# A change to a kernel

A Trainium2 kernel in raw Bass. Each change is traced through the code before it is run; then its result is given, and at the end why.

## The inputs

From the reference program:

~~~python
kernel_name = 'mk_conv_seq_d2_conv_nhwc768_r4_d220d0'
~~~

The reference program's inputs, by name, type and shape:

~~~text
x: float32 [4, 16, 16, 192]
L0_conv_ln1_g: float32 [192]
L0_conv_ln1_b: float32 [192]
L0_conv_qkv_w: float32 [192, 576]
L0_conv_qkv_b: float32 [576]
L0_conv_proj_w: float32 [192, 192]
L0_conv_proj_b: float32 [192]
L0_conv_rel_pos_h: float32 [27, 16]
L0_conv_rel_pos_w: float32 [27, 16]
L0_conv_ln2_g: float32 [192]
L0_conv_ln2_b: float32 [192]
L0_conv_fc1_w: float32 [192, 768]
L0_conv_fc1_b: float32 [768]
L0_conv_fc2_w: float32 [768, 192]
L0_conv_fc2_b: float32 [192]
L1_conv_w1: float32 [2, 8, 24, 24]
L1_conv_b1: float32 [2, 8, 24]
L1_conv_w2: float32 [2, 8, 24, 24]
L1_conv_b2: float32 [2, 8, 24]
~~~

## The kernel

This version passes the check below. Parts that the changes do not touch are left out, as marked.

~~~python
from contextlib import ExitStack
import concourse.bass as bass
from concourse import mybir
import numpy as np
F32 = mybir.dt.float32
F32R = mybir.dt.float32r
ALU = mybir.AluOpType
ACT = mybir.ActivationFunctionType
AX = mybir.AxisListType
B, H, W, C = 4, 16, 16, 192
NH, HD, WS = 12, 16, 14
MLP = 768
EPS = 1e-6
CF = C // 2
NT = B * H * W // 128
HH = NH // 2
WIN = WS * WS
HWIN = WIN // 2
GC = B * WIN
QB, QR, QN = GC, GC + 128, GC + 256
PADB = (WS - 2) * WS
PADR = WS * (WS - 2) + (WS - 2) * 2
KB, KPB = GC, GC + 112
KR = KPB + PADB
KPR = KR + 128
KN = KPR + PADR
BIG = 1e30
NB = 8
BS = C // NB
SHRINK = 0.01
NW = 9
CAS = C + 1
# ... lines 33 to 37 left out
    def key(col, kh, kw):
        for part in range(2):
            k[64 + 4 * kh + part, col] = HD ** 0.5
            k[66 + 4 * kw + part, col] = HD ** 0.5
# ... lines 42 to 114 left out
def bank_order():
    count, place = [0] * 8, {}
    def add(key, bank):
        place[key] = (bank, count[bank])
        count[bank] += 1
    turn = [0]
    def rotate(keys):
        for key in keys:
            add(key, turn[0] % 8)
            turn[0] += 1
# ... lines 125 to 133 left out
        for u in range(6):
            add(("S", h, u), (0, 1, 7)[(6 * h + u) % 3])
            add(("E", h, u), (2, 3, 5)[(6 * h + u) % 3])
        add(("pvg", h), 4)
    for n in range(1, NH + 4):
        if n <= NH:
            add(("mx", n - 1), 6)
        if n >= 5 and n % 2 == 1:
            add(("pvw", n // 2 - 2), 6)
    add("f1c", 7)
    for n in range(2):
        for u in range(2):
            add(("eT", u, n), u)
    add(("wT", 0), 0)
    turn[0] = 1
    rotate([("wT", 1), ("eT", 0, 2), ("eT", 1, 2)])
    rotate([("oT", f, bp) for bp in (2, 0, 1) for f in range(2)])
    rotate([("pr", n) for n in range(4)])
    rotate(["w2T", "b2w", "w2p"])
    rotate([("mT", 0, f) for f in range(2)])
    rotate([("f1", 0, m) for m in range(5)])
    rotate([("mT", 1, f) for f in range(2)])
    rotate([("f1", 0, 5)] + [("f1", 1, m) for m in range(6)])
    rotate([("f2", n) for n in range(4)])
    rotate([("fa", n, f) for n in range(4) for f in (1, 0)])
    rotate([("fb", n) for n in range(4)])
    rotate([("fc", f, p) for f in range(2) for p in range(2)])
    rotate([("m1", f, p) for p in range(3) for f in range(2)])
# ... lines 162 to 166 left out
def build(nc, a):
    place = bank_order()
    ctx = ExitStack()
    with ctx:
        def sb(name, shape, dt=F32):
            return ctx.enter_context(nc.sbuf_tensor(name, shape, dt))
        def sem(name):
            return ctx.enter_context(nc.semaphore(name))
        bank = [ctx.enter_context(nc.psum_tensor(f"bank{i}", [128, 512], F32)) for i in range(8)]
        bank_full = [sem(f"bank_full{i}") for i in range(8)]
        bank_free = [sem(f"bank_free{i}") for i in range(8)]
        def ps(key):
            return bank[place[key][0]]
        def filled(key):
            return bank_full[place[key][0]]
        def emptied(key):
            return bank_free[place[key][0]]
        def is_full(key):
            return bank_full[place[key][0]], place[key][1] + 1
        def is_read(key):
            return bank_free[place[key][0]], place[key][1] + 1
        def is_free(key):
            return bank_free[place[key][0]], place[key][1]
        first = sb("first", [128, 128 + 4 + 6])
# ... lines 191 to 194 left out
        ln2 = sb("ln2", [CF, 2, 2])
# ... lines 196 to 198 left out
        f1b = sb("f1b", [128, 6])
        gelu_warm = sb("gelu_warm", [128, 1])
        f1s = sb("f1s", [128, 6])
# ... lines 202 to 209 left out
        with ExitStack() as early:
            wqkv = early.enter_context(nc.sbuf_tensor("wqkv", [CF, 2, 3 * C], F32))
            early.enter_context(nc.sbuf_tensor("beside_wqkv", [CF, 2 * MLP - 6 * C], F32))
            wf1_raw = early.enter_context(nc.sbuf_tensor("wf1_raw", [CF, 2, MLP], F32))
        wf1 = sb("wf1", [CF, 2, 2, MLP], F32R)
        wf2 = sb("wf2", [128, 6, C])
        half4 = sb("half4", [CF, NB // 2])
        w12 = sb("w12", [CF, 2, 2, 2, BS])
        b1c = sb("b1c", [CF, 2, 2])
        b20c = sb("b20c", [CF, 2])
        b2r = sb("b2r", [128, 2, C])
        NOP, NOK, OWN = 6, 6, 5
        Q_STEPS = [(0, 0), (0, 1), (0, 2)]
        K_STEPS = [(0, 3), (0, 4), (0, 5)]
        R_STEPS = [(1, 2), (1, 3), (1, 4), (1, 5)]
        W_STEPS = [(8, 3), (9, 3), (10, 3), (11, 3)]
        B_STEPS = [(NH, 3), (NH + 1, 1), (NH + 1, 3), (NH + 2, 0), (NH + 2, 3)]
        E_LAG = 18
        negmax = sb("negmax", [128, 2, 16])
        negmax2 = sb("negmax2", [128, 2, 2, 2, 8])
        maxt = sb("maxt", [32, 2, 128], F32R)
        def raw(t):
            return t.bitcast(F32)
        ARENA = 32512
        QF_AT = 8 * QN + 4 * QN + 4 * KN + 2 * WS * 84
        with ExitStack() as last:
            last.enter_context(nc.sbuf_tensor("ahead_of_last", [128, QF_AT], F32))
            q_last = last.enter_context(nc.sbuf_tensor("q_last", [128, QN], F32R))
            k_last = last.enter_context(nc.sbuf_tensor("k_last", [128, KN], F32R))
        arena = sb("arena", [128, ARENA])
        with ExitStack() as scores:
            qop = scores.enter_context(nc.sbuf_tensor("qop", [128, OWN, QN], F32R))
            kop = scores.enter_context(nc.sbuf_tensor("kop", [128, OWN, KN], F32R))
        with ExitStack() as mlp:
            h2t = mlp.enter_context(nc.sbuf_tensor("h2t", [CF, 2, 2, 1024], F32R))
        later = sb("later", [128, OWN * QN + OWN * KN])
        def layout(*items, at=0):
            views = []
            for rows, dims, dt in items:
                n = int(np.prod(dims))
                v = arena[0:rows, at:at + n]
                if dt is not F32:
                    v = v.bitcast(dt)
                names = "abcdefg"[:len(dims)]
                if len(dims) > 1:
                    v = v.rearrange(f"p ({' '.join(names)}) -> p {' '.join(names)}",
                                    **{names[i]: dims[i] for i in range(len(dims))})
                views.append(v)
                at += n
            assert at <= ARENA, at
            return views
# ... lines 261 to 283 left out
        def edges(h):
            return (pwb2, pwr2) if h % 3 == 2 else (pwb[:, h % 3], pwr[:, h % 3])
        def qo(h):
            return qop[:, h % NOP] if h % NOP < OWN else q_last[:, :]
        def ko(h):
            return kop[:, h % NOK] if h % NOK < OWN else k_last[:, :]
        xn_at = vaug_at + 11 * NH * 32
        xn = arena[:, xn_at:xn_at + NT * C].rearrange("p (t c) -> p t c", t=NT)
        qw = arena[0:CF, xn_at:xn_at + 1024]
        rows_at = xn_at + NT * C
        rows_k = arena[64:128, rows_at:rows_at + KN]
        rows_q = arena[96:128, 0:QN]
        x1_at = 2 * MLP + 2 * 1024
        gl_at = x1_at + 3 * NT * C
        on, onw, rden, rdenw = layout(
            (HWIN, (2, B, C), F32),
            (128, (2, C), F32),
            (HWIN, (2, NH, B), F32),
            (128, (NH, 2), F32), at=gl_at + 6 * 1024)
        ot, x1, x1b, x1n, gl = layout(
            (CF, (2, 1024), F32),
            (128, (NT, C), F32),
# ... lines 306 to 321 left out
        def over(at, rows, a, b):
            return later[0:rows, at:at + a * b].rearrange("p (a b) -> p a b", a=a)
# ... lines 324 to 340 left out
        small_in = sem("small_in")
        weights_in = sem("weights_in")
        relw_in = [sem(f"relw_in{i}") for i in range(2)]
        wqkv_in = sem("wqkv_in")
        bv_in = sem("bv_in")
        rows_in = sem("rows_in")
        late_in = sem("late_in")
        wf1_in = sem("wf1_in")
        wf1_high = sem("wf1_high")
        wf1_scaled = sem("wf1_scaled")
        wf1_split = sem("wf1_split")
        h2_high = sem("h2_high")
        tables_in = sem("tables_in")
        qrows_set = sem("qrows_set")
        qrows_copied = sem("qrows_copied")
        krows_set = [sem(f"krows_set{i}") for i in range(NOK)]
        set_up = sem("set_up")
        zeros_set = sem("zeros_set")
        ones_set = sem("ones_set")
# ... lines 360 to 405 left out
        GROUPS = [(0, 2 * WIN), (2 * WIN, 4 * WIN), (GC, QN)]
        def win(t, piece, b0, nb):
            if piece == "G":
                return t[:, b0 * WIN:(b0 + nb) * WIN].rearrange("p (b h w) -> p b h w", b=nb, h=WS)
            if piece == "B":
                return t[:, QB + b0 * 28:QB + (b0 + nb) * 28].rearrange("p (b h w) -> p b h w", b=nb, h=2)
            return t[:, QR + b0 * 32:QR + (b0 + nb) * 32].rearrange("p (b h w) -> p b h w", b=nb, h=H)
        def nat(t, piece, nb):
            v = t.rearrange("p (b h w) -> p b h w", b=nb, h=H)
            return {"G": v[:, :, 0:WS, 0:WS], "B": v[:, :, WS:H, 0:WS], "R": v[:, :, :, WS:W]}[piece]
# ... lines 416 to 432 left out
        def q_rows(h, part):
            f, j = h // HH, h % HH
            src = q2[j:j + HH * (HD - 1) + 1:HH, f, part, None, :].to_broadcast([HD, 2, QN])
            return raw(qo(h)[32 * part:32 * part + 32]), raw(src)
# ... lines 437 to 460 left out
            def load_maxima(h):
                sp.wait_ge(*is_read(("mx", h)))
                sp.dma_start(raw(qo(h)[126:128, 0:GC]), raw(maxt[0:16, h % 2, 0:HWIN])).then_inc(maxg_loaded[h % 2], 16)
                sp.dma_start(raw(qo(h)[126:128, QB:QN]), raw(maxt[16:32:4, h % 2])).then_inc(maxw_loaded[h % 2], 16)
# ... lines 465 to 484 left out
        def _(pool):
# ... lines 486 to 492 left out
            def scales(ln, t0, n):
                nc.gpsimd.tensor_tensor(rstd[:, ln, t0:t0 + n], veps[:, ln, t0:t0 + n], mhalf[:, 0:n],
                                        ALU.pow).then_inc(rstd_done, 1)
# ... lines 496 to 500 left out
            def halves(row):
                return row.rearrange("n o -> (n o)").rearrange("(f p) -> p f", p=CF)
# ... lines 503 to 521 left out
            def pad_k(f):
                pool.wait_ge(*is_read(("k", f, 2)))
                for at, n in ((KPB + 16, PADB - 16), (KPR, PADR)):
                    nc.gpsimd.tensor_copy(k2[:, f, :, at:at + n],
                                          k2[:, f, :, KPB:KPB + 1].to_broadcast([CF, 2, n])).then_inc(k_padded, 1)
# ... lines 527 to 545 left out
            for f in range(2):
                for j in range(HH):
# ... lines 548 to 565 left out
                    if h == OWN - 1:
                        for c in range(2):
                            pool.dma_start(wf1_raw[:, c], a["fc1_w"][CF * c:CF * c + CF, :]).then_inc(wf1_in, 16)
                        for dst, src in later_inputs[12:]:
                            pool.dma_start(dst, src, allow_slow_non_contiguous=True).then_inc(late_in, 16)
                    if h + 1 < NH:
                        load_k(h + 1)
                    if h < 2:
                        pool.wait_ge(k_padded, 2)
                        pool.wait_ge(krows_set[2 + h], 1)
                        nc.gpsimd.tensor_copy(kop[64:128, 3 + h], rows_k).then_inc(krows_set[3 + h], 1)
                    if h == OWN - 1:
                        pool.wait_ge(krows_set[4], 1)
                        pad_k(1)
            for i in range(NOP):
                pool.wait_ge(r_loaded[i], 16 * len(range(i, HH, NOP)))
            for h in range(NH - NOK, NH):
                pool.wait_ge(k_loaded[h % NOK], 32 * (h // NOK + 1))
            pool.wait_ge(late_in, 15 * 16)
            for t in range(NT):
                nc.gpsimd.tensor_tensor(xt[:, t], xt[:, t], pb[:], ALU.add).then_inc(xpb_done, 1)
            nc.gpsimd.tensor_tensor(wsum[:, 0], w12[:, 1, 0], w12[:, 1, 1], ALU.add).then_inc(wsum_done, 1)
            nc.gpsimd.tensor_tensor(wsum[:, 1], w12[:, 1, 0], w12[:, 1, 1], ALU.subtract).then_inc(wsum_done, 1)
            pool.wait_ge(wsum_done, 2)
            for i in range(2):
                for x in range(2):
                    nc.gpsimd.tensor_tensor(
                        wbd[:, i, x].rearrange("p f (n o) -> p f n o", n=NB // 2),
                        (w12[:, 0, x] if i == 0 else wsum[:, x])[:, :, None].to_broadcast([CF, 2, NB // 2, BS]),
                        half4[:, None, :, None].to_broadcast([CF, 2, NB // 2, BS]), ALU.mult).then_inc(wbd_done, 1)
            pool.wait_ge(wbd_done, 4)
            nc.gpsimd.tensor_tensor(wps[:], wbd[:, 1, 0], wbd[:, 1, 1], ALU.add).then_inc(wps_done, 1)
            pool.wait_ge(*is_full("f1c"))
            pool.wait_ge(*is_full(("pvw", NH // 2 - 1)))
            for dst, name in stage_tables:
                pool.dma_start(dst, a[name]).then_inc(tables_in, 16)
            for c in range(2):
                pool.wait_ge(wf1_high, 2 * (c + 1))
                nc.gpsimd.tensor_tensor(wf1_raw[:, c], wf1_raw[:, c], ln2[:, c, 0:1].to_broadcast([CF, MLP]),
                                        ALU.mult).then_inc(wf1_scaled, 1)
            for c in range(2):
                pool.wait_ge(wf1_scaled, c + 1)
                nc.gpsimd.tensor_tensor(wf1[:, 1, c], wf1_raw[:, c], wf1[:, 0, c].bitcast(F32),
                                        ALU.subtract).then_inc(wf1_split, 1)
            nc.gpsimd.tensor_tensor(bsum, b2r[:, 0], b2r[:, 1], ALU.add).then_inc(bsum_done, 1)
            for i in range(2):
                pool.wait_ge(veps_done, 5 + i)
                scales(1, 4 * i, 4)
            for n in range(4):
                pool.wait_ge(*is_read(("pr", n)))
                for t in (2 * n, 2 * n + 1):
                    nc.gpsimd.tensor_tensor(x1b[:, t], x1[:, t], f2b[:], ALU.add).then_inc(x1b_done, 1)
        def grid_read(eng, f, bp, into):
            key = ("hT", bp, f)
            eng.wait_ge(*is_full(key))
            into(win(h1t[:, f], "G", 2 * bp, 2), nat(ps(key)[0:CF, :], "G", 2)).then_inc(h1_grid[f], 1)
        def edges_read(f, bp, into):
            key = ("hT", bp, f)
            into(win(h1t[:, f], "B", 2 * bp, 2), nat(ps(key)[0:CF, :], "B", 2))
            into(win(h1t[:, f], "R", 2 * bp, 2), nat(ps(key)[0:CF, :], "R", 2)).then_inc(emptied(key), 1)
        def outputs_read(eng, copy, f, bp):
            key = ("oT", f, bp)
            eng.wait_ge(*is_full(key))
            if bp < 2:
                ins = copy(nat(ot[:, f, 512 * bp:512 * bp + 512], "G", 2),
                           ps(key)[0:CF, 0:2 * WIN].rearrange("p (b h w) -> p b h w", b=2, h=WS))
            else:
                copy(nat(ot[:, f], "B", B), ps(key)[0:CF, 0:112].rearrange("p (b h w) -> p b h w", b=B, h=2))
                ins = copy(nat(ot[:, f], "R", B),
                           ps(key)[0:CF, 128:256].rearrange("p (b h w) -> p b h w", b=B, h=H))
            ins.then_inc(emptied(key), 1)
        def fa_places(n):
            return (lambda bank: bank[0:CF, 0:400].rearrange("p (t m) -> p t m", t=2)[:, :, 0:128]
                    .rearrange("p t (m h) -> p t m h", m=16),
                    lambda row: row.rearrange("p (m g) -> p m g", m=16)[:, :, 16 * n:16 * n + 16]
                    .rearrange("p m (t h) -> p t m h", t=2))
        def flipped(copy, n, f):
            src = ps(("fa", n, f))[0:CF, 0:400].rearrange("p (t m) -> p t m", t=2)
            dst = an[:, f].rearrange("p (v g) -> p v g", v=NW)[:, :, 16 * n:16 * n + 16]
            return copy(dst.rearrange("p v (t h) -> p t v h", t=2),
                        src[:, :, 128:200].rearrange("p t (v h) -> p t v h", v=NW))
        def ia_places(n):
            if n < 2:
                return (lambda bank: bank[0:CF, 0:448].rearrange("p (t m g) -> p t m g", t=2, m=16),
                        lambda row: row.rearrange("p (m g) -> p m g", m=16)[:, :, 28 * n:28 * n + 28]
                        .rearrange("p m (t g) -> p t m g", t=2))
            return (lambda bank: bank[0:CF, 0:128].rearrange("p (m g) -> p m g", m=16),
                    lambda row: row.rearrange("p (m g) -> p m g", m=16)[:, :, 56:64])
        def by_parity(key):
            return ps(key)[:, 0:2 * C].rearrange("p (j s k) -> p j s k", j=2, s=2)
        def interleaved(t):
            return t[:, :, 0:C].rearrange("p j (k s) -> p j s k", s=2)
        def ib_read(eng, copy, n):
            key = ("ib", n)
            eng.wait_ge(*is_full(key))
            dst = ibq[:, 2 * n:2 * n + 2]
            copy(interleaved(dst), by_parity(key))
            copy(dst[:, :, C:C + 1], by_parity(key)[:, :, 0, 0:1]).then_inc(emptied(key), 1)
        def k_places(key, f, g, part):
            c0, c1 = GROUPS[g]
            src = ps(key)[0:CF, 0:c1 - c0]
            if g < 2:
                return k2[:, f, part, c0:c1], src
            dst = k2[:, f, part, KB:KB + 2 * (KR - KB)].rearrange("p (g c) -> p g c", g=2)[:, :, 0:128]
            return dst, src.rearrange("p (g c) -> p g c", g=2)
# ... lines 671 to 673 left out
            def normalised_odd(i):
                t = 2 * i + 1
                act.wait_ge(nmr_done, i + 1)
                nc.scalar.activation(xn[:, t], xt[:, t], ACT.Identity, scale=rstd[:, 0, t:t + 1],
                                     bias=nmr[:, t:t + 1]).then_inc(xn_odd, 1)
            def scaled(f):
                return lambda dst, src: nc.scalar.activation(dst, src, ACT.Identity, scale=ln1[:, f, 0:1],
                                                             bias=ln1[:, f, 1:2])
# ... lines 682 to 692 left out
            def rel_high(f, axis, p):
                key = ("rel", f, axis, p)
                act.wait_ge(*is_full(key))
                for src, dst in rel_pieces(axis, ps(key)[0:84, :], p, relc[:, f, axis, 0]):
                    ins = nc.scalar.copy(dst, src)
                ins.then_inc(r_high, 1)
# ... lines 699 to 713 left out
            def k_high_part(f, g):
                key = ("k", f, g)
                act.wait_ge(*is_full(key))
                dst, src = k_places(key, f, g, 0)
                nc.scalar.activation(dst, src, ACT.Identity, bias=bqkv[:, 2 + f:3 + f]).then_inc(k_high, 1)
# ... lines 719 to 779 left out
            nc.scalar.copy(w2t.rearrange("p x f c -> p (x f c)"), ps("w2T")[0:CF, 0:4 * CF]).then_inc(emptied("w2T"), 1)
            act.wait_ge(late_in, 15 * 16)
            def h2_high_part(bp):
                for f in range(2):
                    key = ("mT", bp, f)
                    act.wait_ge(*is_full(key))
                    nc.scalar.copy(h2t[:, 0, f, 512 * bp:512 * bp + 512], ps(key)[0:CF, :]).then_inc(h2_high, 1)
# ... lines 787 to 806 left out
            def difference_kept(f, p):
                key, (c0, c1) = ("m1", f, p), ((0, 252), (252, 504), (504, 576))[p]
                act.wait_ge(*is_full(key))
                nc.scalar.copy(od[:, f, c0:c1], ps(key)[0:CF, 256:256 + c1 - c0]).then_inc(od_kept, 1)
            def mixed(f, p):
                c0, c1 = ((0, 252), (252, 504), (504, 576))[p]
                act.wait_ge(*is_read(("m1", f, p)))
                nc.scalar.activation(o1[:, :, f, c0:c1], o1[:, :, f, c0:c1], ACT.Relu).then_inc(o1_done, 1)
# ... lines 815 to 837 left out
        def _(dve):
            def pair_stats(ln, i, src):
                for t in (2 * i, 2 * i + 1):
                    ins = nc.vector.bn_stats(stats[:, ln, t], src[:, t])
                ins.then_inc(stats_done, 1)
            def means_and_variances(ln, t0, n):
                for t in range(t0, t0 + n):
                    ins = nc.vector.bn_aggr(mv[:, ln, t], stats[:, ln, t])
                ins.then_inc(mean_done, 1)
                means[0] += 1
                dve.wait_ge(mean_done, means[0])
                nc.vector.tensor_scalar(veps[:, ln, t0:t0 + n], mv[:, ln, t0:t0 + n, 1], EPS, None,
                                        ALU.add).then_inc(veps_done, 1)
            means = [0]
            nc.vector.memset(vaug[:, :, :, HD:2 * HD], 1.0).then_inc(ones_set, 1)
            def measured(i):
                dve.wait_ge(x_in[i], 16)
                pair_stats(0, i, xt)
                dve.wait_ge(stats_done, i + 1)
                means_and_variances(0, 2 * i, 2)
            def normalised_even(i):
                t = 2 * i
                dve.wait_ge(rstd_done, i + 1)
                nc.vector.scalar_tensor_tensor(nmr[:, t:t + 2], mv[:, 0, t:t + 2, 0], -1.0, rstd[:, 0, t:t + 2],
                                               ALU.mult, ALU.mult).then_inc(nmr_done, 1)
                nc.vector.tensor_scalar(xn[:, t], xt[:, t], mv[:, 0, t, 0:1], rstd[:, 0, t:t + 1], ALU.subtract,
                                        ALU.mult).then_inc(xn_even, 1)
# ... lines 865 to 869 left out
            def scaled(dst, src):
                return nc.vector.tensor_scalar(dst, src, ln1[:, 1, 0:1], ln1[:, 1, 1:2], ALU.mult, ALU.add)
# ... lines 872 to 874 left out
            def rel_low(f, axis, p):
                key = ("rel", f, axis, p)
                dve.wait_ge(r_high, 4 * f + 2 * axis + p + 1)
                part = ps(key)[0:84, :]
                for (src, low), (_, high) in zip(rel_pieces(axis, part, p, relc[:, f, axis, 1]),
                                                 rel_pieces(axis, part, p, relc[:, f, axis, 0])):
                    ins = nc.vector.tensor_tensor(low, src, high.bitcast(F32), ALU.subtract)
                ins.then_inc(emptied(key), 1)
            def q_low(f, g):
                key, (c0, c1) = ("q", f, g), GROUPS[g]
                dve.wait_ge(q_high, 3 * f + g + 1)
                nc.vector.scalar_tensor_tensor(q2[:, f, 1, c0:c1], ps(key)[0:CF, 0:c1 - c0], bqkv[:, f:f + 1],
                                               q2[:, f, 0, c0:c1].bitcast(F32), ALU.add,
                                               ALU.subtract).then_inc(emptied(key), 1)
            def turned(f):
                dve.wait_ge(q_high, 3 * (f + 1))
                nc.vector.tensor_copy(qw.rearrange("p (w b h) -> p b h w", w=W, b=B),
                                      qf[:, f].rearrange("p (b h w) -> p b h w", b=B, h=H)).then_inc(q_turned, 1)
            def k_low(f, g):
                key = ("k", f, g)
                dve.wait_ge(k_high, 3 * f + g + 1)
                dst, src = k_places(key, f, g, 1)
                high, _ = k_places(key, f, g, 0)
                nc.vector.scalar_tensor_tensor(dst, src, bqkv[:, 2 + f:3 + f], high.bitcast(F32), ALU.add,
                                               ALU.subtract).then_inc(emptied(key), 1)
# ... lines 900 to 902 left out
            def values(n):
                key = ("v", n)
                dve.wait_ge(*is_full(key))
                rows, tiles = (HWIN, 2) if n < 4 else ((112, 1), (128, 1))[n - 4]
                t = 2 * n if n < 4 else 4 + n
                nc.vector.tensor_tensor(
                    vaug[0:rows, t:t + tiles, :, 0:HD],
                    ps(key)[0:rows, 0:tiles * C].rearrange("p (t h d) -> p t h d", t=tiles, h=NH),
                    bv[0:rows, None].to_broadcast([rows, tiles, C]).rearrange("p t (h d) -> p t h d", h=NH),
                    ALU.add).then_inc(emptied(key), 1)
# ... lines 913 to 925 left out
            def over_sums(key, src, rd, dst):
                dve.wait_ge(*is_full(key))
                nc.vector.reciprocal(rd, src[:, :, :, HD]).then_inc(rden_done, 1)
                recips[0] += 1
                dve.wait_ge(rden_done, recips[0])
                nc.vector.tensor_tensor(dst, src[:, :, :, 0:HD], rd[:, :, :, None].to_broadcast(list(dst.shape)),
                                        ALU.mult).then_inc(emptied(key), 1)
            def tokens_g(u, n):
                key = ("eT", u, n)
                over_sums(key, ps(key)[0:HWIN, :].rearrange("p (h b d) -> p h b d", h=4, b=B),
                          rden[:, u, 4 * n:4 * n + 4],
                          on[:, u].rearrange("p b (h d) -> p h b d", h=NH)[:, 4 * n:4 * n + 4])
            def tokens_w(n):
                key, hs = ("wT", n), (8, 4)[n]
                over_sums(key, ps(key)[:, 0:64 * hs].rearrange("p (h g d) -> p h g d", h=hs, g=2),
                          rdenw[:, 8 * n:8 * n + hs],
                          onw.rearrange("p g (h d) -> p h g d", h=NH)[:, 8 * n:8 * n + hs])
            def second_half(n, u):
                if (n, u) in Q_STEPS:
                    q_low(1, Q_STEPS.index((n, u)))
                if (n, u) == Q_STEPS[-1]:
                    turned(1)
                if (n, u) in K_STEPS:
                    k_low(1, K_STEPS.index((n, u)))
                if (n, u) in R_STEPS:
                    rel_low(1, *divmod(R_STEPS.index((n, u)), 2))
            def edges_kept(i):
                key = ("pvw", i)
                dve.wait_ge(*is_full(key))
                nc.vector.tensor_copy(evw[:, i], ps(key)[:, 0:128]).then_inc(emptied(key), 1)
# ... lines 956 to 958 left out
            for n in range(NH + 3):
                for u in range(6):
# ... lines 961 to 967 left out
                        nc.vector.tensor_reduce(negmax[0:rows, n % 2, at:at + cols],
                                                ps(key)[0:rows, 0:cols * width].rearrange("p (t k) -> p t k", t=cols),
                                                AX.X, ALU.max, negate=True).then_inc(emptied(key), 1)
                    if u > 0:
                        second_half(n, u - 1)
                    if u == 0 and n >= 6 and n % 2 == 0:
                        edges_kept((n - 6) // 2)
                    if n in (NH, NH + 1) and u in (2, 4):
                        tokens_g(u // 2 - 1, n - NH)
                    if n == NH + 1 and u == 5:
                        tokens_w(0)
                if n < NH:
                    dve.wait_ge(*is_read(("S", n, 4)))
                    dve.wait_ge(*is_read(("S", n, 5)))
                    if n >= 2:
                        dve.wait_ge(*is_full(("mx", n - 2)))
                    whole, parts = negmax[:, n % 2], negmax2[:, n % 2]
                    whole = whole.rearrange("p (a b) -> p a b", a=2)
                    nc.vector.tensor_copy(parts[:, :, 0].bitcast(F32R), whole).then_inc(max_high, 1)
                    dve.wait_ge(max_high, n + 1)
                    nc.vector.tensor_tensor(parts[:, :, 1], whole, parts[:, :, 0], ALU.subtract).then_inc(max_split, 1)
                second_half(n, 5)
            edges_kept(NH // 2 - 1)
            dve.wait_ge(*is_full("f1c"))
            nc.vector.tensor_tensor(f1s[:], ps("f1c")[:, 0:6], f1b[:], ALU.add).then_inc(emptied("f1c"), 1)
            tokens_w(1)
            for u in range(2):
                tokens_g(u, 2)
            for bp in (2, 0, 1):
                outputs_read(dve, nc.vector.tensor_copy, 1, bp)
            dve.wait_ge(xpb_done, NT)
            def residual(n):
                key = ("pr", n)
                dve.wait_ge(*is_full(key))
                nc.vector.tensor_tensor(x1[:, 2 * n:2 * n + 2], ps(key)[:, 0:2 * C].rearrange("p (t c) -> p t c", t=2),
                                        xt[:, 2 * n:2 * n + 2], ALU.add).then_inc(emptied(key), 1)
            def x1_normalised(i):
                dve.wait_ge(rstd_done, 5 + i)
                for t in range(4 * i, 4 * i + 4):
                    ins = nc.vector.tensor_scalar(x1n[:, t], x1[:, t], mv[:, 1, t, 0:1], rstd[:, 1, t:t + 1],
                                                  ALU.subtract, ALU.mult)
                ins.then_inc(x1n_done, 1)
            def h2_low_part(bp):
                for f in range(2):
                    key = ("mT", bp, f)
                    dve.wait_ge(h2_high, 2 * bp + f + 1)
                    nc.vector.tensor_tensor(h2t[:, 1, f, 512 * bp:512 * bp + 512], ps(key)[0:CF, :],
                                            h2t[:, 0, f, 512 * bp:512 * bp + 512].bitcast(F32),
                                            ALU.subtract).then_inc(emptied(key), 1)
            for n in range(2):
                residual(n)
                dve.wait_ge(*is_read(("pr", n)))
                pair_stats(1, n, x1)
            dve.wait_ge(stats_done, 6)
            means_and_variances(1, 0, 4)
            residual(2)
            x1_normalised(0)
            residual(3)
            dve.wait_ge(late_in, 15 * 16)
            h2_low_part(0)
            dve.wait_ge(*is_full("w2p"))
            dve.wait_ge(wps_done, 1)
            nc.vector.tensor_tensor(wab[:, 0], ps("w2p")[0:CF, 0:2 * CF].rearrange("p (f c) -> p f c", f=2),
                                    wbd[:, 1, 0], ALU.add)
            nc.vector.tensor_tensor(wab[:, 1], ps("w2p")[0:CF, 2 * CF:4 * CF].rearrange("p (f c) -> p f c", f=2),
                                    wps[:], ALU.add).then_inc(emptied("w2p"), 1)
            dve.wait_ge(*is_full("b2w"))
            dve.wait_ge(bsum_done, 1)
            nc.vector.tensor_tensor(bs, ps("b2w")[:, 0:C], bsum, ALU.add).then_inc(emptied("b2w"), 1)
            for n in range(2, 4):
                dve.wait_ge(*is_read(("pr", n)))
# ... lines 1039 to 1049 left out
            def halves_summed(key, other, places, to):
                dve.wait_ge(*is_full(key))
                dve.wait_ge(*is_read(other))
                src, dst = places
                nc.vector.tensor_tensor(dst(to[:, 0]), src(ps(key)), dst(half1), ALU.add).then_inc(summed, 1)
            def halves_subtracted(key, places, to):
                src, dst = places
                return nc.vector.tensor_tensor(dst(to[:, 1]), src(ps(key)), dst(half1), ALU.subtract)
# ... lines 1058 to 1112 left out
        def _(pe):
            mm = nc.tensor.matmul
            def kept_busy(passes):
                for _ in range(passes):
                    mm(bank[7][:, 0:128], zeros[:], zeros[:], start=True, stop=True)
# ... lines 1118 to 1120 left out
            def tokens_turned(bp):
                for i in (2 * bp, 2 * bp + 1):
                    for t, done in ((2 * i, xn_even), (2 * i + 1, xn_odd)):
                        pe.wait_ge(done, i + 1)
                        for f in range(2):
                            key, at = ("hT", bp, f), 128 * (t - 4 * bp)
                            ins = nc.tensor.transpose(ps(key)[0:CF, at:at + 128], xn[:, t, CF * f:CF * f + CF], ident)
                            if t == 4 * bp + 3:
                                ins.then_inc(filled(key), 1)
                    if i == 0:
                        kept_busy(3)
            def rel(f, axis, p):
                pe.wait_ge(q_high, 3 * (f + 1))
                if axis == 1:
                    pe.wait_ge(q_turned, f + 1)
                pe.wait_ge(relw_in[axis], 16)
                qb = qf[:, f].rearrange("p (b h w) -> p b h w", b=B, h=H)
                key = ("rel", f, axis, p)
                pe.wait_ge(*is_free(key))
                for i in range(8):
                    r = 8 * p + i
                    rhs = qb[:, :, r, :] if axis == 0 else qw[:, 64 * r:64 * r + 64]
                    ins = mm(ps(key)[0:84, 64 * i:64 * i + 64], relw[:, axis, r % WS], rhs, start=True, stop=True)
                ins.then_inc(filled(key), 1)
            def values(n):
                key = ("v", n)
                pe.wait_ge(*is_free(key))
                for c in range(2):
                    pe.wait_ge(h1_grid[c], 1)
                spans = [(HWIN * (2 * n + t), HWIN) for t in range(2)] if n < 4 else [((QB, 112), (QR, 128))[n - 4]]
                for t, (c0, rows) in enumerate(spans):
                    for c in range(2):
                        ins = mm(ps(key)[0:rows, C * t:C * t + C], h1t[:, c, c0:c0 + rows], wqkv[:, c, 2 * C:3 * C],
                                 start=c == 0, stop=c == 1)
                ins.then_inc(filled(key), 1)
            def product(name, f, g):
                key, (c0, c1), x = (name, f, g), GROUPS[g], "qk".index(name)
                pe.wait_ge(*is_free(key))
                for c in range(2):
                    if g < 2:
                        pe.wait_ge(h1_grid[c], g + 1)
                    else:
                        pe.wait_ge(*is_read(("hT", 0, c)))
                        pe.wait_ge(*is_read(("hT", 1, c)))
                for c in range(2):
                    ins = mm(ps(key)[0:CF, 0:c1 - c0], wqkv[:, c, C * x + CF * f:C * x + CF * f + CF],
                             h1t[:, c, c0:c1], start=c == 0, stop=c == 1)
                ins.then_inc(filled(key), 1)
            tokens_turned(0)
            kept_busy(6)
# ... lines 1171 to 1174 left out
            values(0)
            pe.wait_ge(set_up, 2)
            for name in "qk":
                for g in (1, 2):
                    product(name, 0, g)
            for n in range(4):
                rel(0, *divmod(n, 2))
            for n in range(1, 6):
                values(n)
            def bias_through_fc1(m):
                if m == 0:
                    pe.wait_ge(wf1_in, 32)
                    pe.wait_ge(late_in, 15 * 16)
                    pe.wait_ge(*is_free("f1c"))
                for c in range(2):
                    ins = mm(ps("f1c")[:, m:m + 1], wf1_raw[:, c, 128 * m:128 * m + 128], ln2[:, c, 1:2],
                             start=c == 0, stop=c == 1)
                if m == 5:
                    ins.then_inc(filled("f1c"), 1)
            def maxima(h):
                o = h % NOP
                for u in range(6):
                    key = ("S", h, u)
                    if u == 0:
                        if h < OWN:
                            pe.wait_ge(q_first[o], 32)
                        else:
                            pe.wait_ge(q_loaded[o], 32 * (h // NOP + (o == OWN)))
                        if h == OWN:
                            pe.wait_ge(qrows_copied, 32)
                        pe.wait_ge(r_loaded[o], 16 * (h // NOP + 1))
                        pe.wait_ge(k_loaded[h % NOK], 32 * (h // NOK + 1))
                        pe.wait_ge(krows_set[h % NOK], 16 if h % NOK == OWN else 1)
                    pe.wait_ge(*is_free(key))
                    if u < 4:
                        for t in range(2):
                            c0 = WIN * u + HWIN * t
                            ins = mm(ps(key)[0:HWIN, WIN * t:WIN * t + WIN], qo(h)[0:126, c0:c0 + HWIN],
                                     ko(h)[0:126, WIN * u:WIN * u + WIN], start=True, stop=True)
                    else:
                        q0, k0, k1 = ((QB, KB, KR), (QR, KR, KN))[u - 4]
                        ins = mm(ps(key)[:, 0:k1 - k0], qo(h)[0:126, q0:q0 + 128], ko(h)[0:126, k0:k1],
                                 start=True, stop=True)
                    ins.then_inc(filled(key), 1)
                    yield
            def shifted(h):
                o = h % NOP
                for u in range(6):
# ... lines 1223 to 1225 left out
                    if u == 4:
                        pe.wait_ge(maxw_loaded[h % 2], 16 * (h // 2 + 1))
                    pe.wait_ge(*is_free(key))
                    if u < 4:
                        chunks = [(WIN * u + HWIN * c, HWIN, WIN * c) for c in range(2)]
# ... lines 1231 to 1255 left out
            def values_w(i):
                key = ("pvw", i)
                pe.wait_ge(*is_free(key))
                pe.wait_ge(*is_read(("E", 2 * i + 1, 4)))
                pe.wait_ge(*is_read(("E", 2 * i + 1, 5)))
                for c in range(3):
                    for e in range(2):
                        below, right = edges(2 * i + e)
                        for g, (src, own, pad) in enumerate(((below, 112, 84), (right, 128, 96))):
                            rows, tile = (own, 8 + g) if c == 0 else (pad, 10)
                            q0 = 32 * (2 * e + g)
                            ins = mm(ps(key)[q0:q0 + 32, 0:128], vaug[0:rows, tile, 2 * i + e],
                                     src[0:rows, 128 * c:128 * c + 128], start=c == 0, stop=c == 2)
                ins.then_inc(filled(key), 1)
            def max_rows(h):
                key = ("mx", h)
                pe.wait_ge(*is_free(key))
                pe.wait_ge(max_split, h + 1)
                nc.tensor.transpose(ps(key)[0:32, 0:128], negmax2[:, h % 2].rearrange("p a t b -> p (a t b)"),
                                    ident[:]).then_inc(filled(key), 1)
            def tokens_g(u, n):
                key = ("eT", u, n)
                pe.wait_ge(*is_free(key))
                pe.wait_ge(*is_read(("pvg", 4 * n + 3)))
                for i in range(4):
                    ins = nc.tensor.transpose(ps(key)[0:HWIN, 128 * i:128 * i + 128],
                                              ev[:, 4 * n + i, HWIN * u:HWIN * u + HWIN], ident[:])
                ins.then_inc(filled(key), 1)
            def tokens_w(n):
                key, pairs = ("wT", n), (range(0, 4), range(4, 6))[n]
                pe.wait_ge(*is_free(key))
                pe.wait_ge(*is_read(("pvw", pairs[-1])))
                for i, p in enumerate(pairs):
                    ins = nc.tensor.transpose(ps(key)[:, 128 * i:128 * i + 128], evw[:, p], ident[:])
                ins.then_inc(filled(key), 1)
            pe.wait_ge(v_padded, 1)
            pe.wait_ge(qrows_copied, 16)
            for n in range(NH + 3):
                first = maxima(n) if n < NH else None
                for u in range(6):
                    m, e = divmod(6 * n + u - E_LAG, 6)
                    if 0 <= m < NH and e == 0:
                        second = shifted(m)
                    if first:
                        next(first)
                    if (n, u) in Q_STEPS:
                        product("q", 1, Q_STEPS.index((n, u)))
                    if (n, u) in K_STEPS:
                        product("k", 1, K_STEPS.index((n, u)))
                    if (n, u) in R_STEPS:
                        rel(1, *divmod(R_STEPS.index((n, u)), 2))
                    if (n, u) in B_STEPS:
                        bias_through_fc1(B_STEPS.index((n, u)))
                    if 0 <= m < NH:
                        next(second)
                    if u == 2 and 1 <= n <= NH:
                        max_rows(n - 1)
                    if u == 5 and n >= 5 and n % 2 == 1:
                        values_w(n // 2 - 2)
                    if e == 5 and 0 <= m < NH:
                        values_g(m)
                    if n in (NH, NH + 1) and u in (2, 4):
                        tokens_g(u // 2 - 1, n - NH)
                    if n == NH + 1 and u == 5:
                        tokens_w(0)
            values_w(NH // 2 - 1)
            bias_through_fc1(5)
            tokens_w(1)
            for u in range(2):
                tokens_g(u, 2)
            for bp in (2, 0, 1):
                for f in range(2):
                    key = ("oT", f, bp)
                    pe.wait_ge(*is_free(key))
                    for k in (("eT", 0, 2), ("eT", 1, 2)) if bp < 2 else (("wT", 0), ("wT", 1)):
                        pe.wait_ge(*is_read(k))
                    for i in range(4 if bp < 2 else 2):
# ... lines 1333 to 1336 left out
                        else:
                            ins = nc.tensor.transpose(ps(key)[0:CF, 128 * i:128 * i + 128],
                                                      onw[:, i, CF * f:CF * f + CF], ident[:])
                    ins.then_inc(filled(key), 1)
            pe.wait_ge(late_in, 15 * 16)
            pe.wait_ge(weights_in, 32)
            for n in range(4):
                key = ("pr", n)
                pe.wait_ge(*is_free(key))
                for f in range(2):
                    pe.wait_ge(*is_read(("oT", f, 2)))
                    pe.wait_ge(*is_read(("oT", f, n // 2)))
                for t in range(2):
                    for c in range(2):
                        ins = mm(ps(key)[:, C * t:C * t + C], ot[:, c, 128 * (2 * n + t):128 * (2 * n + t) + 128],
                                 wproj[:, c], start=c == 0, stop=c == 1)
                ins.then_inc(filled(key), 1)
            pe.wait_ge(wbd_done, 4)
            pe.wait_ge(*is_free("w2T"))
            for i in range(4):
                ins = nc.tensor.transpose(ps("w2T")[0:CF, CF * i:CF * i + CF], wbd[:, 1, i // 2, i % 2],
                                          ident[0:CF, 0:CF])
            ins.then_inc(filled("w2T"), 1)
            pe.wait_ge(*is_free("b2w"))
            for f in range(2):
                ins = mm(ps("b2w")[:, CF * f:CF * f + CF], b20c[:, f:f + 1].to_broadcast([CF, 128]), wbd[:, 1, 1, f],
                         start=True, stop=True)
            ins.then_inc(filled("b2w"), 1)
            pe.wait_ge(*is_free("w2p"))
            pe.wait_ge(*is_read("w2T"))
            for i in range(4):
                ins = mm(ps("w2p")[0:CF, CF * i:CF * i + CF], w2t[:, i // 2, i % 2], wbd[:, 1, 1, i % 2],
                         start=True, stop=True)
            ins.then_inc(filled("w2p"), 1)
            def normalised_t(bp):
                pe.wait_ge(x1n_done, bp + 1)
                for f in range(2):
                    key = ("mT", bp, f)
                    pe.wait_ge(*is_free(key))
                    for t in range(4):
                        ins = nc.tensor.transpose(ps(key)[0:CF, 128 * t:128 * t + 128],
                                                  x1n[:, 4 * bp + t, CF * f:CF * f + CF], ident[:])
                    ins.then_inc(filled(key), 1)
            def hidden(n, ms):
                for m in ms:
                    key = ("f1", n, m)
                    pe.wait_ge(*is_free(key))
                    for i, (x, w, c) in enumerate(((0, 0, 0), (0, 1, 0), (0, 0, 1), (0, 1, 1), (1, 0, 0), (1, 0, 1))):
                        if x == 0:
                            pe.wait_ge(h2_high, 2 * n + c + 1)
                        else:
                            pe.wait_ge(*is_read(("mT", n, c)))
                        ins = mm(ps(key)[:, :], wf1[:, w, c, 128 * m:128 * m + 128],
                                 h2t[:, x, c, 512 * n:512 * n + 512], start=i == 0, stop=i == 5)
                    ins.then_inc(filled(key), 1)
            pe.wait_ge(wf1_split, 2)
            normalised_t(0)
            hidden(0, range(0, 5))
# ... lines 1395 to 1397 left out
            for n in range(4):
                key = ("f2", n)
                pe.wait_ge(*is_free(key))
                for m in range(6):
                    pe.wait_ge(*is_read(("f1", n // 2, m)))
                for t in range(2):
                    for m in range(6):
                        ins = mm(ps(key)[:, C * t:C * t + C], gl[:, m, 128 * (2 * n + t):128 * (2 * n + t) + 128],
                                 wf2[:, m], start=m == 0, stop=m == 5)
                ins.then_inc(filled(key), 1)
            pe.wait_ge(tables_in, 6 * 16)
            for n in range(4):
# ... lines 1410 to 1417 left out
            def over_channels(key, n, s, src):
                if s == 0:
                    pe.wait_ge(*is_free(key))
                for t in range(2):
                    j, at = 2 * n + t, C * t + CF * s
                    ins = mm(ps(key)[:, at:at + CF], src[:, s, 128 * j:128 * j + 128], cas[:, s],
                             start=True, stop=True)
                if s == 1:
                    ins.then_inc(filled(key), 1)
# ... lines 1427 to 1501 left out
_INS = {"x": "x", "L0_conv_ln1_g": "ln1_g", "L0_conv_ln1_b": "ln1_b", "L0_conv_qkv_w": "qkv_w",
# ... lines 1503 to 1506 left out
def kernel(**inputs):
# ... lines 1508 to 1512 left out
    def by_dim(v):
        return np.ascontiguousarray(v.reshape(*v.shape[:-1], 6, HH, HD).swapaxes(-1, -2).reshape(v.shape))
    given["qkv_w_dj"] = np.concatenate([by_dim(given["qkv_w"])[:, :2 * C], given["qkv_w"][:, 2 * C:]], 1)
    given["qkv_b_dj"] = np.ascontiguousarray(by_dim(given["qkv_b"]).reshape(6, CF).T)
    def spread(v):
        out = np.zeros((HD, HH, WS, WS, HH), np.float32)
        at = np.arange(WS)[:, None] - np.arange(WS)[None] + WS - 1
        for j in range(HH):
            out[:, j, :, :, j] = v[at].transpose(2, 0, 1)
        return out.reshape(CF, WS, WS * HH)
# ... lines 1523 to 1531 left out
    for name, v in {**given, **tables()}.items():
        arrays[f"in_{name}"] = v
        aps[name] = nc.dram_tensor(f"in_{name}", v.shape, mybir.dt.from_np(v.dtype), kind="ExternalInput").ap()
    aps["scratch"] = nc.dram_tensor("scratch", (B, H, W, C), F32, kind="Internal").ap()
    aps["out"] = nc.dram_tensor("out_dram", (B, H, W, C), F32, kind="ExternalOutput").ap()
# ... lines 1537 to 1540 left out
~~~

## The check

Each version is built for the chip and then run in the instruction-level simulator with its race detector on. The run must end, and the outputs must be finite and agree with the reference within bounds. A version can fail by a data race, a semaphore race, a deadlock, NaN or inf, wrong values, a read of memory that it has not written, or a refusal by the build. The simulator fills memory that was never written with NaN and refuses most reads of bytes that still belong to an earlier tile. The race detector takes semaphore waits and drains, with what follows from them, as order. Queue order serves between TensorE's matmuls and transposes, except in the row-tile case below; on another engine it does not order a compute instruction's write after an earlier compute instruction's read, whatever the distance. It also counts as data races, when nothing orders them, two engines on one PSUM bank and 32-partition quadrant, reads included; two matmuls from different row tiles of one tiling mode into one bank and quadrant; and two Pool instructions in which different Q7 cores both read or both write the same 16 partitions, the cores being counted from each operand's start partition. A wait on an engine's compute instruction covers its earlier compute instructions. Most reads of SBUF or PSUM bytes last written under another tensor's name are refused, padding included.

## Change 1, to the kernel above

~~~diff
--- before.py
+++ after.py
@@ -140,7 +140,6 @@
             add(("mx", n - 1), 6)
         if n >= 5 and n % 2 == 1:
             add(("pvw", n // 2 - 2), 6)
-    add("f1c", 7)
     for n in range(2):
         for u in range(2):
             add(("eT", u, n), u)
@@ -149,7 +148,7 @@
     rotate([("wT", 1), ("eT", 0, 2), ("eT", 1, 2)])
     rotate([("oT", f, bp) for bp in (2, 0, 1) for f in range(2)])
     rotate([("pr", n) for n in range(4)])
-    rotate(["w2T", "b2w", "w2p"])
+    rotate(["w2T", "b2w", "w2p", "f1c"])
     rotate([("mT", 0, f) for f in range(2)])
     rotate([("f1", 0, m) for m in range(5)])
     rotate([("mT", 1, f) for f in range(2)])
@@ -223,7 +222,7 @@
         K_STEPS = [(0, 3), (0, 4), (0, 5)]
         R_STEPS = [(1, 2), (1, 3), (1, 4), (1, 5)]
         W_STEPS = [(8, 3), (9, 3), (10, 3), (11, 3)]
-        B_STEPS = [(NH, 3), (NH + 1, 1), (NH + 1, 3), (NH + 2, 0), (NH + 2, 3)]
+        L_STEPS = [(NH, 5), (NH + 1, 1)]
         E_LAG = 18
         negmax = sb("negmax", [128, 2, 16])
         negmax2 = sb("negmax2", [128, 2, 2, 2, 8])
@@ -293,6 +292,7 @@
         rows_at = xn_at + NT * C
         rows_k = arena[64:128, rows_at:rows_at + KN]
         rows_q = arena[96:128, 0:QN]
+        wf1_f32, = layout((CF, (2, MLP), F32))
         x1_at = 2 * MLP + 2 * 1024
         gl_at = x1_at + 3 * NT * C
         on, onw, rden, rdenw = layout(
@@ -347,7 +347,7 @@
         late_in = sem("late_in")
         wf1_in = sem("wf1_in")
         wf1_high = sem("wf1_high")
-        wf1_scaled = sem("wf1_scaled")
+        wf1_again = sem("wf1_again")
         wf1_split = sem("wf1_split")
         h2_high = sem("h2_high")
         tables_in = sem("tables_in")
@@ -582,6 +582,8 @@
             for h in range(NH - NOK, NH):
                 pool.wait_ge(k_loaded[h % NOK], 32 * (h // NOK + 1))
             pool.wait_ge(late_in, 15 * 16)
+            for c in range(2):
+                pool.dma_start(wf1_f32[:, c], a["fc1_w"][CF * c:CF * c + CF, :]).then_inc(wf1_again, 16)
             for t in range(NT):
                 nc.gpsimd.tensor_tensor(xt[:, t], xt[:, t], pb[:], ALU.add).then_inc(xpb_done, 1)
             nc.gpsimd.tensor_tensor(wsum[:, 0], w12[:, 1, 0], w12[:, 1, 1], ALU.add).then_inc(wsum_done, 1)
@@ -595,18 +597,9 @@
                         half4[:, None, :, None].to_broadcast([CF, 2, NB // 2, BS]), ALU.mult).then_inc(wbd_done, 1)
             pool.wait_ge(wbd_done, 4)
             nc.gpsimd.tensor_tensor(wps[:], wbd[:, 1, 0], wbd[:, 1, 1], ALU.add).then_inc(wps_done, 1)
-            pool.wait_ge(*is_full("f1c"))
             pool.wait_ge(*is_full(("pvw", NH // 2 - 1)))
             for dst, name in stage_tables:
                 pool.dma_start(dst, a[name]).then_inc(tables_in, 16)
-            for c in range(2):
-                pool.wait_ge(wf1_high, 2 * (c + 1))
-                nc.gpsimd.tensor_tensor(wf1_raw[:, c], wf1_raw[:, c], ln2[:, c, 0:1].to_broadcast([CF, MLP]),
-                                        ALU.mult).then_inc(wf1_scaled, 1)
-            for c in range(2):
-                pool.wait_ge(wf1_scaled, c + 1)
-                nc.gpsimd.tensor_tensor(wf1[:, 1, c], wf1_raw[:, c], wf1[:, 0, c].bitcast(F32),
-                                        ALU.subtract).then_inc(wf1_split, 1)
             nc.gpsimd.tensor_tensor(bsum, b2r[:, 0], b2r[:, 1], ALU.add).then_inc(bsum_done, 1)
             for i in range(2):
                 pool.wait_ge(veps_done, 5 + i)
@@ -940,6 +933,10 @@
                 over_sums(key, ps(key)[:, 0:64 * hs].rearrange("p (h g d) -> p h g d", h=hs, g=2),
                           rdenw[:, 8 * n:8 * n + hs],
                           onw.rearrange("p g (h d) -> p h g d", h=NH)[:, 8 * n:8 * n + hs])
+            def fc1_low(c):
+                dve.wait_ge(wf1_high, 2 * (c + 1))
+                nc.vector.scalar_tensor_tensor(wf1[:, 1, c], wf1_raw[:, c], ln2[:, c, 0:1], wf1[:, 0, c].bitcast(F32),
+                                               ALU.mult, ALU.subtract).then_inc(wf1_split, 1)
             def second_half(n, u):
                 if (n, u) in Q_STEPS:
                     q_low(1, Q_STEPS.index((n, u)))
@@ -974,6 +971,8 @@
                         edges_kept((n - 6) // 2)
                     if n in (NH, NH + 1) and u in (2, 4):
                         tokens_g(u // 2 - 1, n - NH)
+                    if (n, u) in L_STEPS:
+                        fc1_low(L_STEPS.index((n, u)))
                     if n == NH + 1 and u == 5:
                         tokens_w(0)
                 if n < NH:
@@ -988,8 +987,6 @@
                     nc.vector.tensor_tensor(parts[:, :, 1], whole, parts[:, :, 0], ALU.subtract).then_inc(max_split, 1)
                 second_half(n, 5)
             edges_kept(NH // 2 - 1)
-            dve.wait_ge(*is_full("f1c"))
-            nc.vector.tensor_tensor(f1s[:], ps("f1c")[:, 0:6], f1b[:], ALU.add).then_inc(emptied("f1c"), 1)
             tokens_w(1)
             for u in range(2):
                 tokens_g(u, 2)
@@ -1024,6 +1021,8 @@
             x1_normalised(0)
             residual(3)
             dve.wait_ge(late_in, 15 * 16)
+            dve.wait_ge(*is_full("f1c"))
+            nc.vector.tensor_tensor(f1s[:], ps("f1c")[:, 0:6], f1b[:], ALU.add).then_inc(emptied("f1c"), 1)
             h2_low_part(0)
             dve.wait_ge(*is_full("w2p"))
             dve.wait_ge(wps_done, 1)
@@ -1181,16 +1180,6 @@
                 rel(0, *divmod(n, 2))
             for n in range(1, 6):
                 values(n)
-            def bias_through_fc1(m):
-                if m == 0:
-                    pe.wait_ge(wf1_in, 32)
-                    pe.wait_ge(late_in, 15 * 16)
-                    pe.wait_ge(*is_free("f1c"))
-                for c in range(2):
-                    ins = mm(ps("f1c")[:, m:m + 1], wf1_raw[:, c, 128 * m:128 * m + 128], ln2[:, c, 1:2],
-                             start=c == 0, stop=c == 1)
-                if m == 5:
-                    ins.then_inc(filled("f1c"), 1)
             def maxima(h):
                 o = h % NOP
                 for u in range(6):
@@ -1304,8 +1293,6 @@
                         product("k", 1, K_STEPS.index((n, u)))
                     if (n, u) in R_STEPS:
                         rel(1, *divmod(R_STEPS.index((n, u)), 2))
-                    if (n, u) in B_STEPS:
-                        bias_through_fc1(B_STEPS.index((n, u)))
                     if 0 <= m < NH:
                         next(second)
                     if u == 2 and 1 <= n <= NH:
@@ -1319,7 +1306,6 @@
                     if n == NH + 1 and u == 5:
                         tokens_w(0)
             values_w(NH // 2 - 1)
-            bias_through_fc1(5)
             tokens_w(1)
             for u in range(2):
                 tokens_g(u, 2)
@@ -1368,6 +1354,14 @@
                 ins = mm(ps("w2p")[0:CF, CF * i:CF * i + CF], w2t[:, i // 2, i % 2], wbd[:, 1, 1, i % 2],
                          start=True, stop=True)
             ins.then_inc(filled("w2p"), 1)
+            pe.wait_ge(wf1_again, 32)
+            pe.wait_ge(late_in, 15 * 16)
+            pe.wait_ge(*is_free("f1c"))
+            for m in range(6):
+                for c in range(2):
+                    ins = mm(ps("f1c")[:, m:m + 1], wf1_f32[:, c, 128 * m:128 * m + 128], ln2[:, c, 1:2],
+                             start=c == 0, stop=c == 1)
+            ins.then_inc(filled("f1c"), 1)
             def normalised_t(bp):
                 pe.wait_ge(x1n_done, bp + 1)
                 for f in range(2):
~~~

### Trace

1. The diff, hunk by hunk.
 - `bank_order`: `f1c` leaves bank 7 and joins `rotate(["w2T", "b2w", "w2p", "f1c"])`; every later rotated key shifts by one bank.
 - `B_STEPS` goes, `L_STEPS = [(12,5),(13,1)]` comes.
 - `wf1_f32`: arena columns 0 to 1536, rows 0 to 95, fp32.
 - Semaphore `wf1_scaled` is replaced by `wf1_again`.
 - Pool: two DMAs of `fc1_w` into `wf1_f32`; the `f1c` wait, the two scaling ops and the two subtracts go.
 - DVE: `fc1_low(c)` writes `wf1[:, 1, c]` and increments `wf1_split`; the `f1s` add moves behind `residual(3)`.
 - PE: `bias_through_fc1` goes; twelve `f1c` matmuls on `wf1_f32` follow `w2p`.

2. Banks. After `turn[0] = 1`: wT1, eT02, eT12 take 1, 2, 3; the oT keys take 4, 5, 6, 7, 0, 1; pr takes 2 to 5; w2T 6, b2w 7, w2p 0, f1c 1. Then mT(0,·) 2, 3; f1(0,0..4) 4, 5, 6, 7, 0; mT(1,·) 1, 2; f1(0,5) 3; f1(1,0..5) 4, 5, 6, 7, 0, 1; f2 2 to 5; fa 6, 7, 0, 1, 2, 3, 4, 5. Does PE fill each bank in the listed order? Bank 1: oT(1,1), f1c, mT(1,0), f1(1,5), matching the printed program order. Bank 7: S keys, then oT(1,0), b2w, f1(0,3), f1(1,3). `is_free` comes from `place`, so the counts follow the shift. The unseen tail of `bank_order` is partly left out and is not guessed at.

3. Does the shift create a cycle? f1(0,3) waits for b2w to be read and f1(0,4) for w2p. DVE reads both after `h2_low_part(0)`, which needs `h2_high` of mT(0,·), which needs only PE's `normalised_t(0)`, issued before `hidden`. b2w also needs `bsum_done` from Pool, and Pool reaches bsum after `is_full(("pvw", 5))`, without any need of f1. f1(0,2) sits on w2T, read by the scalar copy into `w2t`. mT(1,0) waits for f1c's read by DVE, which precedes `h2_low_part(0)`. mT(1,1) waits for mT(0,0), read in `h2_low_part(0)`. No cycle closes.

4. f1c itself. PE waits `wf1_again` 32, `late_in` 240, and bank 1 free, i.e. oT(1,1) read by DVE. For m = 0 to 5, two matmuls with `start=c == 0` and `stop=c == 1`; each column's group ends before the next start, so clearing the bank's bits harms nothing: the Trainium skill's PSUM page says `first_mm` clears bits, not data. The twelfth matmul increments `filled("f1c")` once. DVE waits for it and reads `[:, 0:6]` over 128 partitions, all written, since lhsT has 128 columns. Operands are fp32 in SBUF on 96 partitions, as legal as the removed pair.

5. `wf1_f32` in the arena: who else uses columns 0 to 1536? `rows_q` is rows 96 to 127, disjoint from rows 0 to 95. The first items are in left-out lines, but `QF_AT = 8 * QN + 4 * QN + 4 * KN + 2 * WS * 84` suggests relc (8·1040), q2 (4·1040) and k2 (4·1384). All are indexed f-first: an f=0 half would be 4160, 2080 or 2768 columns, each over 1536. So whichever stands first, the DMA would overwrite only f=0 data, for heads 0 to 5.

6. Are the reads of f=0 data over when the DMA is issued? Ahead of it Pool has `pool.wait_ge(r_loaded[i], 16 * len(range(i, HH, NOP)))`, i.e. 16 for i = 0 to 5: exactly the loads of heads 0 to 5. Then `k_loaded[h % NOK]` at 64 for h = 6 to 11. A k load of head 6 to 11 reuses the operand slot of head h−6, so it must follow PE's matmuls of that head, and those waited for `q_first` or `q_loaded`, `r_loaded` and `k_loaded`. `load_k` is left out, yet slot reuse needs that order for the given kernel to be race-free. Heads 6 to 11 read the f=1 half, which lies higher.

7. After the DMA, does something write columns 0 to 1536 before PE reads? `x1_at = 2 * MLP + 2 * 1024` with `ot` of 2·1024 columns ahead of x1 puts ot at 1536, directly behind the new buffer. on starts at `gl_at + 6 * 1024` = 1536 + 2048 + 4608 + 6144 = 14336. The remaining views of lines 306 to 321, and the destinations of `stage_tables`, are left out; `later` is a separate allocation over the qop and kop bytes. Nothing printed collides, but this is the least visible spot. Write and read both go under the name arena.

8. `fc1_low`. The early stack puts wqkv (1152 columns) and its neighbour (384) under `wf1[:, 0]`, and wf1_raw (1536) under `wf1[:, 1]`. So `wf1[:, 1, c]` is exactly the bytes of `wf1_raw[:, c]`, and each element is read and written at one address by one instruction. Could the 2-port hazard for overlapping operands apply? The skill's VectorE page gives that mode to single-source ops; here there are two tensor inputs, and the overlap is exact. c=1 reads columns 768 to 1535 of wf1_raw, untouched by c=0. No later reader of wf1_raw is printed, and wf1 is then read under its own name.

9. Ordering for `fc1_low`. DVE waits `wf1_high` at 2 and 4. Four `W_STEPS` at (8,3) to (11,3) presumably increment it one each, two per c; the removed Pool code used the same thresholds for a write over `wf1_raw[:, c]`, so the scalar reads are finished by then. Does DVE have wf1_raw and ln2 in memory? It waits on neither `wf1_in` nor `late_in` here. The scalar producer must scale wf1_raw by `ln2[:, c, 0]` for the subtraction to make sense, so it had to be ordered after both loads, and DVE inherits this through `wf1_high`. The producer's lines are left out. At (12,5) and (13,1) the values come from scalar steps before head 12's time, so DVE cannot block them.

10. Arithmetic: raw·g − high, previously product then subtract on Pool, gives the same low part; out is F32R as before. `wf1_split` reaches 2 and PE waits for 2 before `hidden`.

11. Removed waits. Pool loses `is_full("f1c")` ahead of `stage_tables` and bsum. In the old code its last producer was `bias_through_fc1(5)`, issued right after `values_w(5)`; the wait on pvw 5 remains and covers all earlier PE work, including `values_g(11)`. Only bias matmuls fell out of cover, and they no longer exist. The lost `wf1_high` waits concern scalar steps up to (11,3); pvw 5 needs E(11,5) read by an engine further on, so bsum loses nothing visible.

12. f1s. `f1b` is covered by `dve.wait_ge(late_in, 15 * 16)` just above. The gelu's wait is not printed, but f1(0,m) needs mT(0,c) read by DVE, and that instruction follows the f1s add on DVE, so even a consumer waiting only on f1 is covered. `wf1_again`: two DMAs make 32, one wait at 32, no other increment.

13. Weighing. No certain fault was found. The riskiest access is the DMA into arena columns 0 to 1536; it is closed backward by the `r_loaded` and `k_loaded` waits and forward by `pe.wait_ge(wf1_again, 32)`, with left-out views as the remaining doubt. Forecast: the version passes.

Verdict before the run: it passes the check (chance of passing: 77 in 100).

### Result

The version passed the check. It also gave the right result on a Trainium2 chip.

## Why change 1 passed

A near version read memory that it had not written, or went out of bounds:

~~~text
RuntimeError: Attempt to read data for sbuf tensor wf1_raw (id: 25) accessed memory that's potentially conflicting with
  - wf1 (line 171, 
~~~

From that version to this one:

~~~diff
--- before.py
+++ after.py
@@ -293,4 +293,5 @@
         rows_k = arena[64:128, rows_at:rows_at + KN]
         rows_q = arena[96:128, 0:QN]
+        wf1_f32, = layout((CF, (2, MLP), F32))
         x1_at = 2 * MLP + 2 * 1024
         gl_at = x1_at + 3 * NT * C
@@ -347,4 +348,5 @@
         wf1_in = sem("wf1_in")
         wf1_high = sem("wf1_high")
+        wf1_again = sem("wf1_again")
         wf1_split = sem("wf1_split")
         h2_high = sem("h2_high")
@@ -581,4 +583,6 @@
                 pool.wait_ge(k_loaded[h % NOK], 32 * (h // NOK + 1))
             pool.wait_ge(late_in, 15 * 16)
+            for c in range(2):
+                pool.dma_start(wf1_f32[:, c], a["fc1_w"][CF * c:CF * c + CF, :]).then_inc(wf1_again, 16)
             for t in range(NT):
                 nc.gpsimd.tensor_tensor(xt[:, t], xt[:, t], pb[:], ALU.add).then_inc(xpb_done, 1)
@@ -1351,10 +1355,10 @@
                          start=True, stop=True)
             ins.then_inc(filled("w2p"), 1)
-            pe.wait_ge(wf1_in, 32)
+            pe.wait_ge(wf1_again, 32)
             pe.wait_ge(late_in, 15 * 16)
             pe.wait_ge(*is_free("f1c"))
             for m in range(6):
                 for c in range(2):
-                    ins = mm(ps("f1c")[:, m:m + 1], wf1_raw[:, c, 128 * m:128 * m + 128], ln2[:, c, 1:2],
+                    ins = mm(ps("f1c")[:, m:m + 1], wf1_f32[:, c, 128 * m:128 * m + 128], ln2[:, c, 1:2],
                              start=c == 0, stop=c == 1)
             ins.then_inc(filled("f1c"), 1)
~~~

The change lets VectorE write `wf1[:, 1, c]` during the head loop, and those are the bytes of `wf1_raw[:, c]`: `wqkv` (1152 columns) and `beside_wqkv` (384) fill 1536, so `wf1_raw` starts where `wf1[:, 1]` does. The `f1c` matmuls now come after `w2p`, long after `fc1_low`, and still need the unscaled fc1 weights. What keeps this right is `mm(ps("f1c")[:, m:m + 1], wf1_f32[:, c, ...]`, fed by the second load of `a["fc1_w"]` and `pe.wait_ge(wf1_again, 32)`.

In the near version those matmuls read `wf1_raw` behind `wf1_in`. The message refuses a read of `wf1_raw` conflicting with `wf1`. It does not name the instruction; likely the first `f1c` matmul, since the four differing places serve only its operand. The deciding rule is the check's refusal of bytes last written under another name, confirmed by the message. On a chip (the near version is not run there) the matmul would multiply the low parts rather than the weights.

Before change 1, `bias_through_fc1(5)` preceded Pool's writes through `pool.wait_ge(*is_full("f1c"))`.

The new buffer takes arena columns 0 to 1536; the Pool waits on `r_loaded` and `k_loaded` precede its load.

The trace in hindsight. Step 8 decides: it finds `wf1[:, 1, c]` on the bytes of `wf1_raw[:, c]` and closes with "No later reader of wf1_raw is printed", the condition the near version breaks; steps 1 and 4 have the new operand and its wait. The trace did not spell out that the old operand would have been refused. Step 2 calls the order of bank 1 printed, though the calls that fill mT(1,0) and f1(1,5) stand in left-out lines. Step 5 passes over the last term of `QF_AT`, `2 * WS * 84`, which fits `relw` and is not f-first, so its "whichever stands first" is not shown. Steps 5 and 6 rest on inferred arena order and the left-out `load_k`, step 7 on left-out views and the inferred place of `ot`, step 9 on the unprinted scalar producer of `wf1_high`. The pass shows no conflict the check can see at those places, and the chip gave the right result; the exact layout stays unprinted.

To carry over. When a late consumer is moved behind an in-place rewrite of its operand's bytes, work out the aliasing from the allocation sizes, then check that the consumer reads a copy loaded elsewhere, with its own wait.
